# A change to a kernel

A Trainium2 kernel in raw Bass. Each change is traced through the code before it is run; then its result is given, and at the end why.

## The inputs

The reference program's inputs, by name, type and shape:

~~~text
L0_attn_x: float32 [16, 256, 128]
L0_attn_Wq: float32 [128, 128]
L0_attn_Wk: float32 [128, 128]
L0_attn_Wv: float32 [128, 128]
L0_attn_Wo: float32 [128, 128]
L0_ffn_Wr: float32 [8, 128]
L0_ffn_A: float32 [8, 64, 128]
L0_ffn_Bw: float32 [8, 128, 64]
L1_attn_Wq: float32 [128, 128]
L1_attn_Wk: float32 [128, 128]
L1_attn_Wv: float32 [128, 256]
L1_attn_Wg: float32 [128, 256]
L1_attn_Wo: float32 [256, 128]
L1_attn_gn_weight: float32 [64]
L1_ffn_Wqkv: float32 [6, 128, 3072]
L1_ffn_q_scale: float32 [6, 64]
L1_ffn_k_scale: float32 [6, 64]
L1_ffn_Wo: float32 [6, 1024, 128]
L1_ffn_ln_g: float32 [6, 128]
L1_ffn_ln_b: float32 [6, 128]
L1_ffn_W1: float32 [6, 128, 682]
L1_ffn_b1: float32 [6, 682]
L1_ffn_W2: float32 [6, 341, 128]
L1_ffn_b2: float32 [6, 128]
~~~

## The kernel

This version passes the check below. Parts that the changes do not touch are left out, as marked.

~~~python
from contextlib import ExitStack
import numpy as np
import concourse.bass as bass
from concourse import mybir
F32 = mybir.dt.float32
BF16 = mybir.dt.bfloat16
ALU = mybir.AluOpType
ACT = mybir.ActivationFunctionType
AX = mybir.AxisListType.X
P = 128
B, T, D = 16, 256, 128
PAD = 40
TILES = T // P
NEG = -1e30
EPS = 1e-5
CH = 512
NCH = B * T // CH
BEHIND = 2
PER = CH // T
# ... lines 20 to 23 left out
RH, RK, RV = 4, 32, 64
DEPTH, WH, WD, WIN = 6, 16, 64, 32
INNER = WH * WD
HALF = 8
STEPS = TILES * (WH // HALF)
NPAIR = HALF // 2
NWIN = P // WIN
MLP = 341
MC, MG = 114, 3
# ... lines 33 to 38 left out
r_weighted r_scaled r_kmasked
r_gated r_turned r_took r_wo r_added r_ready
w_shifted0 w_shifted1 w_fused w_fused_taken0 w_fused_taken1 w_qk w_q_squared w_k_squared w_k_rotated w_q_rotated w_sums w_guarded
# ... lines 42 to 48 stand in the diff
def scoped(phase):
    def run(nc, sem, *args):
        with ExitStack() as stack:
            phase(nc, sem, lambda name, shape: stack.enter_context(nc.sbuf_tensor(name, shape, F32)), *args)
    return run
def program(nc, h, out):
    def sb(name, shape):
        return nc.alloc_sbuf_tensor(name, shape, F32)
    sems = {}
    def sem(name):
        if name not in sems:
            sems[name] = nc.alloc_semaphore(name)
        return sems[name]
# ... lines 62 to 68 stand in the diff
    banks = nc.alloc_psum_tensor("banks", [P, 8, 512], F32)
    a_w = sb("a_w", [P, 4, P])
    a_hm = sb("a_hm", [P, 4])
# ... lines 72 to 85 left out
    w_qk = sb("w_qk", [P, 2 * INNER])
    w_v = sb("w_v", [P, WH // 2, P])
    w_o = sb("w_o", [P, WH // 2, P])
    w_base = sb("w_base", [P, 2 * TILES, 2 * WD])
    w_scl = sb("w_scl", [P, 2 * WD])
    w_tab = sb("w_tab", [P, 2 * TILES, 2 * WD])
    w_mask = sb("w_mask", [P, TILES, 2, P])
    m_w1 = sb("m_w1", [P, 2 * MG, MC])
    m_w2 = sb("m_w2", [MC, MG, P])
    m_col = sb("m_col", [P, 3 + 2 * MG])
    loaded = sem("loaded")
    n_loads = [0]
    with nc.Block() as block:
        @block.sync
        def _(sp):
            def load(dst, src):
# ... lines 102 to 116 left out
            sp.sem_inc(sem("m_residual"), NCH)
            sp.wait_ge(loaded, 16 * n_loads[0])
        @block.vector
        def _(dve):
# ... lines 121 to 123 left out
            nc.vector.memset(eps_col[:], EPS)
    layer_norm(nc, sem, 0, xT, norm, logv, mean_w, eps_col, banks)
    head_attention(nc, sem, xT, norm, banks, ident, a_w, a_hm, a_mask)
    layer_norm(nc, sem, 1, xT, norm, logv, mean_w, eps_col, banks)
    experts(nc, sem, xT, norm, banks, ident, e_wr, e_a, e_b, e_spread, e_before)
    layer_norm(nc, sem, 2, xT, norm, logv, mean_w, eps_col, banks)
    retention(nc, sem, xT, norm, logv, banks, ident, eps_col, r_w, r_wv, r_wg, r_wo, r_gn, r_tab, r_decay, r_hm)
    layer_norm(nc, sem, 3, xT, norm, logv, mean_w, eps_col, banks)
    kept = sb("kept", [P, B, T])
    moved = sem("moved")
# ... lines 134 to 140 stand in the diff
        def _(act):
            for b in range(0, B, PER):
# ... lines 143 to 150 stand in the diff
        def _(dve):
            for b in range(0, B, PER):
                nc.vector.tensor_tensor(kept[:, b:b + PER, :], kept[:, b:b + PER, :], xT[:, b:b + PER, PAD:PAD + T],
                                        ALU.add).then_inc(summed, 1)
        @block.sync
        def _(sp):
            for b in range(0, B, PER):
                sp.wait_ge(summed, b // PER + 1)
                sp.dma_start(out[:, b:b + PER, :], kept[:, b:b + PER, :]).then_inc(stored, 16)
            sp.wait_ge(stored, 16 * (B // PER))
def layer_norm(nc, sem, turn, xT, norm, logv, mean_w, eps_col, banks):
    mean_in, centred = sem("ln_mean"), sem("ln_centred")
    squared, var_in, logged = sem("ln_squared"), sem("ln_var"), sem("ln_logged")
    inverse, scaled = sem("ln_inverse"), sem("ln_scaled")
    done = NCH * turn
# ... lines 166 to 171 left out
    with nc.Block() as block:
        @block.tensor
        def _(pe):
            def variance(c):
                pe.wait_ge(squared, passed(done + c + 1))
                nc.tensor.matmul(banks[:, c, :], mean_w[:], chunk(logv, c), start=True, stop=True).then_inc(var_in, 1)
# ... lines 178 to 207 left out
def head_attention(nc, sem, sb, xT, norm, banks, ident, w, head_mask, mask):
# ... lines 209 to 222 left out
    S = {n: sem("a_" + n) for n in (
        "cleared xcopy proj qmasked vproj vtaken scored masked copied maxed centred0 centred1 exped turned "
        "taken valued logged inverse odone wo_done added").split()}
# ... lines 226 to 242 left out
    with nc.Block() as block:
# ... lines 244 to 249 left out
                pool.sem_inc(sem("gate"), 1)
# ... lines 251 to 268 left out
        def _(pe):
# ... lines 270 to 277 left out
                pe.sem_inc(sem("gate"), 1)
# ... lines 279 to 282 left out
            def iteration(j, k, b, n, live, more):
# ... lines 284 to 295 left out
                if live(0):
# ... lines 297 to 300 left out
                    pe.sem_inc(sem("gate"), 1)
                    for t in range(TILES):
                        for s in range(4):
                            rows = slice(32 * s, 32 * s + 32)
# ... lines 305 to 310 left out
                    pe.sem_inc(sem("gate"), 1)
                    if live(3):
                        pe.wait_ge(S["taken"], passed(n(3) * 3))
                        pe.sem_inc(sem("gate"), 1)
                    turn(0)
                    turn(1)
                if live(3):
# ... lines 318 to 322 left out
                        pe.sem_inc(sem("gate"), 1)
                        nc.tensor.matmul(banks[:, 6 + k3, :], zeros[:, 0:64].bitcast(BF16), zeros[:].bitcast(BF16),
                                         start=True, stop=False)
                    pe.sem_inc(sem("gate"), 1)
                    for t in range(TILES):
                        for add_up in range(2):
                            for s in range(4):
                                cols = slice(32 * j3, 32 * j3 + 32)
                                stationary = ones[:, cols] if add_up else v[k3][:, t, s, cols]
                                lo = T * add_up + P * t
# ... lines 333 to 339 left out
                    pe.sem_inc(sem("gate"), 1)
# ... lines 341 to 345 left out
                    pe.sem_inc(sem("gate"), 1)
# ... lines 347 to 353 left out
        def _(dve):
# ... lines 355 to 358 left out
            def add(b, k):
                dve.wait_ge(S["wo_done"], passed(b + 1))
                rows = xT[:, bass.ds(b, 1), PAD:PAD + T].rearrange("p b t -> p (b t)")
# ... lines 362 to 395 left out
        def _(act):
            nc.scalar.preload_act_table_set("natural_log_exp_and_others")
            def take_queries_keys(b, k):
                act.wait_ge(S["proj"], passed(b + 1))
                nc.scalar.activation(kT[k][:], banks[:, 7 - k, T:2 * T], ACT.Copy)
                for r in range(ROUNDS):
                    last = nc.scalar.activation(qm[k][:, r, :], banks[:, 7 - k, 0:T], ACT.Copy,
                                                scale=head_mask[:, r:r + 1])
# ... lines 404 to 410 left out
            def invert(b, k):
                act.wait_ge(S["valued"], passed(b * ROUNDS))
                nc.scalar.activation(rtotal[:], banks[:, 6 + k, T:2 * T], ACT.Ln).then_inc(S["logged"], 1)
                act.wait_ge(S["logged"], passed(b))
                nc.scalar.activation(rtotal[:], rtotal[:], ACT.Exp, scale=-1.0).then_inc(S["inverse"], 1)
# ... lines 416 to 450 left out
def experts(nc, sem, sb, xT, norm, banks, ident, wr, ea, eb, spread, before):
# ... lines 452 to 464 left out
    gated, mixed, made, applied, added = (sem("e_gated"), sem("e_mixed"), sem("e_made"), sem("e_applied"),
                                          sem("e_added"))
    steps = [0]
    with nc.Block() as block:
# ... lines 469 to 495 left out
        def _(dve):
# ... lines 497 to 520 left out
            with dve.Fori(0, B // 2) as i:
# ... lines 522 to 531 left out
                for k in range(2):
                    b = i * 2 + k
                    dve.wait_ge(applied, passed(b + 1))
                    rows = xT[:, bass.ds(b, 1), PAD:PAD + T].rearrange("p b t -> p (b t)")
# ... lines 536 to 541 left out
def retention(nc, sem, sb, xT, norm, spare, banks, ident, eps_col, w, wv, wg, wo, gn, tab, decay, head_mask):
# ... lines 543 to 553 left out
    power = sb("r_power", [P, TILES * RH])
# ... lines 555 to 557 left out
    squared, sums, ssum, inv = sem("r_squared"), sem("r_sums"), sem("r_ssum"), sem("r_inv")
    weighted, scaled = sem("r_weighted"), sem("r_scaled")
    gated, turned, took, wo_done, added = sem("r_gated"), sem("r_turned"), sem("r_took"), sem("r_wo"), sem("r_added")
    ready, kmasked = sem("r_ready"), sem("r_kmasked")
# ... lines 562 to 569 left out
    with nc.Block() as block:
# ... lines 571 to 577 left out
                    pool.sem_inc(sem("gate"), 1)
# ... lines 579 to 656 left out
        def _(dve):
            def iteration(i, k, live):
# ... lines 659 to 695 left out
                if live(2):
                    dve.wait_ge(wo_done, passed(i - 1))
                    rows = xT[:, bass.ds(i - 2, 1), PAD:PAD + T].rearrange("p b t -> p (b t)")
# ... lines 699 to 701 left out
        def _(act):
            def iteration(i, k, live):
                if live(0):
# ... lines 705 to 709 left out
                    nc.scalar.activation(v[k][:].rearrange("p t n -> p (t n)"), banks[:, 2, :], ACT.Copy)\
                        .then_inc(vgtaken, 1)
                if live(1):
                    act.wait_ge(summed, passed(i))
                    act.wait_ge(ssum, passed(i - 1))
                    nc.scalar.activation(osq[:].rearrange("p h d -> p (h d)"), banks[:, 7, :], ACT.Square)\
                        .then_inc(squared, 1)
                if live(2):
                    act.wait_ge(turned, passed(i - 1))
# ... lines 719 to 726 stand in the diff
    wvo = sb("w_vo", [P, WH, P])
    sq = sb("w_sq", [P, 2, HALF, WD])
    t1 = [sb(f"w_t1{i}", [P, 2 * HALF * WD]) for i in range(2)]
# ... lines 730 to 735 left out
    us = [sb(f"w_us{j}", [P, NWIN, 2, P]) for j in range(STEPS)]
# ... lines 737 to 744 left out
    def slot(buf, i, rows=P):
        return buf[0:rows, i * CH:(i + 1) * CH]
# ... lines 747 to 763 stand in the diff
        def one(j, seq, live, last=False):
            iteration(j, seq, lambda lag: layer * N + seq * STEPS + (j - lag + 1), live, last)
        for j in range(STEPS):
            one(j, 0, lambda lag: lag <= j)
        with eng.Fori(1, B - 1) as seq:
            for j in range(STEPS):
                one(j, seq, lambda lag: True)
        for j in range(STEPS):
# ... lines 772 to 788 left out
    with nc.Block() as block:
        @block.sync
        def _(sp):
            with sp.Fori(0, DEPTH) as layer:
                sp.wait_ge(M["residual"], finished(layer, 0))
                sp.sem_inc(sem("gate"), 1)
                sp.wait_ge(S["u_made"], passed(layer * N * 2 + N))
                sp.sem_inc(sem("gate"), 1)
                for dst, name in ((w1, "m_w1"), (w2, "m_w2"), (col, "m_col")):
                    sp.dma_start(dst[:], h[name][bass.ds(layer, 1)].squeeze(0)).then_inc(S["mlp_weights"], 16)
                sp.wait_ge(S["u_made"], passed((layer + 1) * N * 2))
                sp.sem_inc(sem("gate"), 1)
                sp.wait_ge(S["tabled"], passed(layer + 1))
                sp.sem_inc(sem("gate"), 1)
                sp.wait_ge(M["residual"], finished(layer, 2))
                sp.sem_inc(sem("gate"), 1)
                load_window_weights(sp, S["weights"], h, (layer + 1) % DEPTH, wqk, wv, wo, scl)
        @block.gpsimd
        def _(pool):
# ... lines 808 to 819 stand in the diff
                        nc.gpsimd.tensor_copy(xm[k][rows, :].rearrange("p (b t) -> p b t", b=PER),
                                              xT[rows, bass.ds(c * PER, PER), PAD - back:PAD - back + T])\
# ... lines 822 to 827 stand in the diff
                        pool.wait_ge(S[name], passed(n(0) * 2))
                        v1 = t1[j % 2][:, i * C:(i + 1) * C].rearrange("p (h s d) -> p h s d", s=2, d=WD // 2)
                        v2 = t2[j % 2][:, i * C:(i + 1) * C].rearrange("p (h s d) -> p h s d", s=2, d=WD // 2)
                        nc.gpsimd.tensor_tensor(v1, v1, v2[:, :, ::-1, :], ALU.add).then_inc(S["added"], 1)
                    if live(0):
                        add(1, "k_rotated")
                    if live(2) and j2 < 2:
# ... lines 835 to 837 left out
                        pool.sem_inc(sem("gate"), 1)
                        nc.gpsimd.tensor_copy(edge[j2][:], us[j2][:, NWIN - 1]).then_inc(S["edged"], 1)
                    if live(0):
                        add(0, "q_rotated")
                        pool.wait_ge(S["rnorm"], passed(n(0)))
                        pool.wait_ge(S["added"], passed(n(0) * 2))
                        for i in range(2):
# ... lines 845 to 859 stand in the diff
        def _(pe):
            def fuse(turn, part):
                for par in range(2):
                    if part == 1:
                        pe.wait_ge(S["fused_taken0"], passed(turn * 2 + par + 1))
                        pe.sem_inc(sem("gate"), 1)
                    rows = slice(64 * par, 64 * par + 64)
                    for g in range(NPAIR):
                        last = nc.tensor.matmul(fused_bank(par)[:, g], wv[rows, part * NPAIR + g, :],
                                                wo[rows, part * NPAIR + g, :], start=True, stop=True)
# ... lines 870 to 891 stand in the diff
                        pe.wait_ge(M["normed"], passed(done + c + 1))
                    if not early:
                        pe.wait_ge(M["made"], passed((done + c) * MG + m - 1))
                    pe.sem_inc(sem("gate"), 1)
                    for vg in range(2):
                        last = nc.tensor.matmul(banks[0:MC, pair[vg], :], w1[:, 2 * m + vg, :], nm[k],
                                                start=True, stop=True)
# ... lines 899 to 906 stand in the diff
                        last = nc.tensor.matmul(banks[:, DOWN[k], :], w2[:, m, :], hid[k][m],
                                                start=(m == 0), stop=(m == MG - 1))
                    last.then_inc(M["down"], 1)
                def iteration(j, seq, n, live, final):
                    t, hh = j // 2, j % 2
                    j1, j3 = (j - 1) % STEPS, (j - 3) % STEPS
                    x = xs[t]
                    tail = not live(0)
                    def project(i):
                        nc.tensor.matmul(banks[:, i, :], x[:], wqk[:, i * INNER + hh * C:i * INNER + (hh + 1) * C],
                                         start=True, stop=True).then_inc(S["qk"], 1)
                    def turn(i):
                        pe.wait_ge(S["normed"], passed((n(1) - 1) * 2 + i + 1))
                        pe.sem_inc(sem("gate"), 1)
                        for g in range(NPAIR):
                            lo = i * C + g * P
# ... lines 923 to 925 left out
                    def values(a):
                        if live(1) or a:
                            pe.wait_ge(S["u_taken"], passed((n(0) - 1) * 2 + a))
                        pe.sem_inc(sem("gate"), 1)
                        for w in (2 * a, 2 * a + 1):
                            lo = (w - 2 * a) * 2 * P
# ... lines 932 to 942 left out
                        pe.sem_inc(sem("gate"), 1)
# ... lines 944 to 954 left out
                            pe.wait_ge(S["residual"], passed(tiles(layer, j, seq, 4)))
                        elif hv == 0:
                            pe.wait_ge(M["residual"], finished(layer, 0))
                        pe.sem_inc(sem("gate"), 1)
# ... lines 959 to 975 left out
                    def scores():
# ... lines 977 to 980 left out
                        pe.sem_inc(sem("gate"), 1)
                        tk, hk = j1 // 2, j1 % 2
                        for par in range(2):
                            rows = slice(64 * par, 64 * par + 64)
                            bank = banks[:, 5 + par, 0:2 * P].rearrange("p (a g r) -> p g a r", a=2, r=WIN)
                            for g in range(NPAIR):
                                for w in range(NWIN):
                                    lo = tk * P + WIN * w
# ... lines 989 to 994 left out
                    if live(0):
# ... lines 996 to 1000 left out
                        if hh == 0:
                            pe.wait_ge(S[f"shifted{t}"], passed((layer * (B + 1 - t) + seq) * 2 + 2))
                        pe.sem_inc(sem("gate"), 1)
                        project(1)
                    if tail and j == 1:
                        pe.wait_ge(S["mlp_weights"], layer * 48 + 48)
                        pe.wait_ge(S["u_taken"], passed((layer + 1) * N * 2))
                        up(0, 0, 0, True)
                    if live(1):
                        if live(4):
                            pe.wait_ge(S["p_taken"], passed(n(4)))
                        elif not live(2):
                            pe.wait_ge(M["residual"], finished(layer, 0))
                        turn(0)
                    if live(0):
                        if live(1):
# ... lines 1017 to 1024 stand in the diff
                        pe.wait_ge(S["y_taken"], passed(tiles(layer, j, seq, 4)))
                        pe.sem_inc(sem("gate"), 1)
                        nc.tensor.transpose(banks[:, 7, P:2 * P], ysb[:], ident[:]).then_inc(S["y_turned"], 1)
# ... lines 1028 to 1043 stand in the diff
                        apply_probabilities()
                    if tail and j == 1:
                        pe.wait_ge(S["centred"], passed((layer + 1) * N * 2))
# ... lines 1047 to 1057 stand in the diff
                up(NCH - 1, 1, 1)
                pe.wait_ge(S["weights"], layer * 64 + 128)
                pe.sem_inc(sem("gate"), 1)
                fuse(layer + 1, 0)
                up(NCH - 1, 1, 2)
                down(NCH - 2, 0)
                fuse(layer + 1, 1)
                down(NCH - 1, 1)
# ... lines 1066 to 1071 left out
        def _(dve):
            def tables():
                nc.vector.tensor_tensor(tab[:], base[:], scl[:].unsqueeze(1).broadcast_to([P, 2 * TILES, 2 * WD]),
                                        ALU.mult).then_inc(S["tabled"], 1)
            def take_fused(turn):
                for par in range(2):
                    dve.wait_ge(S["fused"], passed(turn * 4 + 2 + par + 1))
# ... lines 1079 to 1090 stand in the diff
                                                   scalar=b1(m, 0), in1=gel[m], op0=ALU.add, op1=ALU.mult)\
                        .then_inc(M["made"], 1)
                def add_chunk(c, k):
                    dve.wait_ge(M["down"], passed(done + c + 1))
                    rows = xT[:, bass.ds(c * PER, PER), PAD:PAD + T]
                    nc.vector.scalar_tensor_tensor(
                        out=rows, in0=banks[:, DOWN[k], :].rearrange("p (b t) -> p b t", b=PER),
                        scalar=col[:, 2:3], in1=rows, op0=ALU.add, op1=ALU.add).then_inc(M["residual"], 1)
                def iteration(j, seq, n, live, final):
                    t, j2 = j // 2, (j - 2) % STEPS
                    tail = not live(0)
# ... lines 1102 to 1108 left out
                    if live(2):
                        dve.wait_ge(S["scored"], passed(n(2)))
                        score = banks[:, 5:7, 0:2 * P].rearrange("p b (a n) -> p b a n", a=2)
                        nc.vector.tensor_tensor(score, score, mask[:, j2 // 2].unsqueeze(1).broadcast_to([P, 2, 2, P]),
                                                ALU.add).then_inc(S["masked"], 1)
# ... lines 1114 to 1120 left out
                        for par in range(2):
                            nc.vector.tensor_tensor(
                                pr[j2 % 2][:, :, par * NPAIR:(par + 1) * NPAIR].rearrange("p a g r -> p g a r"),
                                heads[:, par], mx[j2 % 2][:, par * NPAIR:(par + 1) * NPAIR].unsqueeze(2).unsqueeze(3)
                                .broadcast_to([P, NPAIR, 2, WIN]), ALU.subtract).then_inc(S["centred"], 1)
                    if live(0):
                        dve.wait_ge(S["k_squared"], passed(n(0)))
                        if live(2):
                            dve.wait_ge(S["turned"], passed(n(2) * 2))
# ... lines 1130 to 1137 stand in the diff
                        rows = xT[:, bass.ds(seq - 1, 1), lo:lo + P].rearrange("p b t -> p (b t)")
                        nc.vector.tensor_tensor(rows, rows, banks[:, 7, P:2 * P], ALU.add).then_inc(S["residual"], 1)
                    if live(0):
                        nc.vector.tensor_reduce(ss[j % 2][:], sq[:].rearrange("p a h d -> p (a h) d"), AX, ALU.add)\
                            .then_inc(S["sums"], 1)
                    if live(2):
# ... lines 1144 to 1153 stand in the diff
                        hidden(0, 0, 2)
# ... lines 1155 to 1162 stand in the diff
                pairs(dve, chunk)
                hidden(NCH - 1, 1, 0)
                hidden(NCH - 1, 1, 1)
                hidden(NCH - 1, 1, 2)
                add_chunk(NCH - 2, 0)
# ... lines 1168 to 1170 left out
                add_chunk(NCH - 1, 1)
# ... lines 1172 to 1177 left out
        def _(act):
            def take_fused(turn):
                for par in range(2):
                    act.wait_ge(S["fused"], passed(turn * 4 + par + 1))
                    nc.scalar.activation(fused_weights(par, 0), fused_bank(par), ACT.Copy).then_inc(S["fused_taken0"], 1)
# ... lines 1183 to 1198 stand in the diff
                        act.wait_ge(M["made"], passed((done + c - 1) * MG + m + 1))
                    nc.scalar.activation(gel[m], banks[0:MC, UP[(k + m) % 2][1], :], ACT.Gelu, bias=b1(m, 1))\
                        .then_inc(M["gelued"], 1)
                def shift(t, seq):
                    src = xT[:, bass.ds(seq, 1), :].rearrange("p b t -> p (b t)")
                    lo = PAD + t * P
# ... lines 1205 to 1216 stand in the diff
                    def values(a):
                        act.wait_ge(S["u_made"], passed((n(0) - 1) * 2 + a + 1))
                        if a == 1 and j < 2 and live(4):
                            act.wait_ge(S["edged"], passed(layer * 2 * B + seq * 2 + j - 1))
                        nc.scalar.activation(us[j][:, 2 * a:2 * a + 2].rearrange("p w a n -> p (w a n)"),
                                             banks[:, 2, :], ACT.Copy).then_inc(S["u_taken"], 1)
# ... lines 1223 to 1236 left out
                    def take_keys():
                        hk, lo = j1 % 2, WIN + (j1 // 2) * P
                        act.wait_ge(S["turned"], passed(n(1) * 2))
                        nc.scalar.activation(kT[:, hk * NPAIR:(hk + 1) * NPAIR, lo:lo + P],
                                             banks[:, 4, :].rearrange("p (g k) -> p g k", k=P), ACT.Copy)\
                            .then_inc(S["k_turned"], 1)
                    def take_probabilities():
                        act.wait_ge(S["p_turned"], passed(n(3)))
                        nc.scalar.activation(prT[:].rearrange("p g q -> p (g q)"), banks[:, 3, :], ACT.Copy)\
                            .then_inc(S["p_taken"], 1)
                    def exponential():
# ... lines 1248 to 1270 stand in the diff
                        act.wait_ge(S["guarded"], passed(n(0)))
                        nc.scalar.activation(lg[:], lg[:], ACT.Ln, scale=65536.0, bias=floor[:, 1:2])\
                            .then_inc(S["logged"], 1)
                        act.wait_ge(S["logged"], passed(n(0)))
                        nc.scalar.activation(rn[j % 2][:], lg[:], ACT.Exp, scale=-0.5).then_inc(S["rnorm"], 1)
                    if live(2):
                        act.wait_ge(S["totalled"], passed(n(2)))
                        nc.scalar.activation(tot[j2 % 2][:], tot[j2 % 2][:], ACT.Ln).then_inc(S["total_logged"], 1)
                        act.wait_ge(S["total_logged"], passed(n(2)))
                        nc.scalar.activation(rl[j2 % 2][:], tot[j2 % 2][:], ACT.Exp, scale=-1.0).then_inc(S["inverse"], 1)
                    if live(0) and j % 2 == 0:
                        if live(1):
                            act.wait_ge(S["u_made"], passed(n(1) * 2))
                        if live(STEPS):
                            act.wait_ge(M["residual"], finished(layer, 0))
                        if j == 0:
# ... lines 1287 to 1306 stand in the diff
                        gelu(0, 0, 2, True)
                act.wait_ge(S["ready"], passed(3))
                act.wait_ge(M["residual"], passed(layer * NCH + 1))
# ... lines 1310 to 1320 stand in the diff
                take_fused(layer + 1)
                gelu(NCH - 1, 1, 2)
# ... lines 1323 to 1325 left out
def load_window_weights(sp, weights, h, layer, wqk, wv, wo, scl):
    def of(name):
        return h[name][bass.ds(layer, 1)] if not isinstance(layer, int) else h[name][layer:layer + 1]
    sp.dma_start(wqk[:], of("w_qk").squeeze(0)).then_inc(weights, 16)
    sp.dma_start(wv[:], of("w_v").squeeze(0)).then_inc(weights, 16)
    sp.dma_start(wo[:], of("w_o").squeeze(0)).then_inc(weights, 16)
    sp.dma_start(scl[:], of("w_scl").broadcast_to([P, 2 * WD])).then_inc(weights, 16)
def arranged(x, **w):
# ... lines 1334 to 1356 left out
    both = np.stack([cos, sin], 1)
# ... lines 1358 to 1366 left out
    power = ((pos - T // 2) / f(WIN // 2)).astype(f)
    scale = ((half + f(0.4 * WD)) / f(1.4 * WD)).astype(f)[None] ** power[:, None]
    cos, sin = np.cos(ang), np.sin(ang)
    tab = np.stack([np.stack([np.concatenate([cos * m, cos * m], 1) for m in (scale * f(8 * 256), 256 / scale)], 1),
# ... lines 1371 to 1386 left out
    t["m_w1"] = groups(h["L1_ffn_W1"])
    w2 = h["L1_ffn_W2"]
    w2 = np.concatenate([w2, np.zeros((DEPTH, MG * MC - MLP, D), w2.dtype)], 1)
# ... lines 1390 to 1405 left out
~~~

## The check

Each version is built for the chip and then run in the instruction-level simulator with its race detector on. The run must end, and the outputs must be finite and agree with the reference within bounds. A version can fail by a data race, a semaphore race, a deadlock, NaN or inf, wrong values, a read of memory that it has not written, or a refusal by the build. The simulator fills memory that was never written with NaN and refuses most reads of bytes that still belong to an earlier tile.

## Change 1, to the kernel above

~~~diff
--- before.py
+++ after.py
@@ -42,7 +42,7 @@
 w_logged w_rnorm w_added w_normed w_turned w_q_turned w_k_turned w_u_made w_u_taken w_edged w_scored w_masked w_maxed
 w_centred w_exped w_totalled w_total_logged w_inverse w_weighted w_p_turned w_p_taken w_valued w_y_taken w_y_turned w_residual
 w_ready w_tabled
-m_early m_shifted m_centred m_squared m_var m_logged m_inverse m_scaled m_normed m_up m_gelued m_made m_down m_residual
+m_shifted m_xturned m_binned m_merged m_varied m_inverse m_applied m_nturned m_normed m_up m_gelued m_made m_down m_residual
 """.split()
 def passed(count):
     return count + 1
@@ -62,7 +62,6 @@
     xT = sb("xT", [P, B + 1, PAD + T])
     ident = sb("ident", [P, P])
     mean_w = sb("mean_w", [P, P])
-    centre_w = sb("centre_w", [P, P])
     norm = sb("norm", [P, B * T])
     logv = sb("logv", [P, B * T])
     eps_col = sb("eps_col", [P, 1])
@@ -134,7 +133,6 @@
     with nc.Block() as block:
         @block.vector
         def _(dve):
-            nc.vector.tensor_tensor(centre_w[:], ident[:], mean_w[:], ALU.subtract)
             for b in range(0, B, PER):
                 nc.vector.tensor_copy(kept[:, b:b + PER, :], xT[:, b:b + PER, PAD:PAD + T]).then_inc(moved, 1)
         @block.scalar
@@ -143,8 +141,7 @@
                 act.wait_ge(moved, b // PER + 1)
                 nc.scalar.activation(xT[:, b:b + PER, PAD:PAD + T],
                                      norm[:, b * T:(b + PER) * T].rearrange("p (b t) -> p b t", b=PER), ACT.Copy)
-    layers(nc, sem, h, xT, norm, logv, banks, ident, mean_w, centre_w, eps_col, w_qk, w_v, w_o, w_base, w_scl, w_tab,
-           w_mask, m_w1, m_w2, m_col)
+    layers(nc, sem, h, xT, norm, logv, banks, ident, w_qk, w_v, w_o, w_base, w_scl, w_tab, w_mask, m_w1, m_w2, m_col)
     stored, summed = sem("stored"), sem("summed")
     with nc.Block() as block:
         @block.vector
@@ -719,8 +716,7 @@
                     nc.scalar.activation(oT[:].rearrange("p c t -> p (c t)"), banks[:, 0, :], ACT.Copy).then_inc(took, 1)
             pipeline(act, iteration)
 @scoped
-def layers(nc, sem, sb, h, xT, spare0, spare1, banks, ident, mean_w, centre_w, eps_col, wqk, wv, wo, base, scl, tab,
-           mask, w1, w2, col):
+def layers(nc, sem, sb, h, xT, spare0, spare1, banks, ident, wqk, wv, wo, base, scl, tab, mask, w1, w2, col):
     N = B * STEPS
     LAG = 4
     xs = [sb(f"w_xs{t}", [P, P]) for t in range(TILES)]
@@ -747,17 +743,23 @@
     xm = [slot(spare0, k) for k in range(2)]
     hid = [[slot(spare0, 2 + k * MG + m, MC) for m in range(MG)] for k in range(2)]
     gel = [slot(spare1, m, MC) for m in range(MG)]
-    squares, logs, scales = (slot(spare1, MG + i) for i in range(3))
+    turned_back = slot(spare1, MG)
+    bins = sb("m_bins", [P, PER * TILES, 6])
+    moments = sb("m_moments", [P, PER * TILES, 2])
+    spread = sb("m_spread", [P, PER * TILES])
+    inverse = sb("m_inverse_std", [P, PER * TILES])
+    power = sb("m_power", [P, PER * TILES])
     nm = [slot(spare1, MG + 3 + k) for k in range(2)]
     S = {n: sem("w_" + n) for n in (
         "weights mlp_weights shifted0 shifted1 fused fused_taken0 fused_taken1 qk q_squared k_squared k_rotated q_rotated sums "
         "guarded logged rnorm added normed turned q_turned k_turned u_made u_taken edged scored masked maxed centred "
         "exped totalled total_logged inverse weighted p_turned p_taken valued y_taken y_turned residual ready tabled").split()}
     M = {n: sem("m_" + n) for n in (
-        "early shifted centred squared var logged inverse scaled normed up gelued made down residual").split()}
+        "shifted xturned binned merged varied inverse applied nturned normed up gelued made down residual").split()}
     C = HALF * WD
     UP = ((2, 4), (5, 6))
-    XC, VAR, DOWN = 0, 1, (3, 7)
+    TM, FM, DOWN = 0, 1, (3, 7)
+    TOKENS = PER * TILES
     def tiles(layer, j, seq, lag):
         return layer * TILES * B + seq * TILES + (j - lag + 1) // 2
     def pipeline(eng, layer, iteration):
@@ -808,12 +810,13 @@
             nc.gpsimd.memset(kT[:, :, 0:WIN], 0.0).then_inc(S["ready"], 1)
             nc.gpsimd.memset(floor[:, 0:1], -1e-24).then_inc(S["ready"], 1)
             nc.gpsimd.memset(floor[:, 1:2], 65536.0 * 1e-24).then_inc(S["ready"], 1)
-            pool.wait_ge(S["ready"], passed(3))
+            nc.gpsimd.memset(power[:], -0.5).then_inc(S["ready"], 1)
+            pool.wait_ge(S["ready"], passed(4))
             pool.sem_inc(sem("gate"), 1)
             def one_layer(layer):
                 def shift_chunk(c, k):
                     pool.wait_ge(S["residual"], passed(layer * B * TILES + 2 * TILES * (c + 1)))
-                    pool.wait_ge(M["centred"], passed(layer * NCH + c - 1))
+                    pool.wait_ge(M["xturned"], passed(layer * NCH + c - 1))
                     pool.sem_inc(sem("gate"), 1)
                     made = (layer * (NCH - 2) + c - 2) * 2
                     for rows, back in ((slice(0, 64), 0), (slice(64, P), 1)):
@@ -822,6 +825,10 @@
                             .then_inc(M["shifted"], 1)
                         pool.wait_ge(M["shifted"], passed(made + 1 + back))
                         pool.sem_inc(sem("gate"), 1)
+                def invert(c):
+                    pool.wait_ge(M["varied"], passed(layer * NCH + c + 1))
+                    pool.sem_inc(sem("gate"), 1)
+                    nc.gpsimd.tensor_tensor(inverse[:], spread[:], power[:], ALU.pow).then_inc(M["inverse"], 1)
                 def iteration(j, seq, n, live, final):
                     j2 = (j - 2) % STEPS
                     def add(i, name):
@@ -845,15 +852,20 @@
                             v1 = t1[j % 2][:, i * C:(i + 1) * C].rearrange("p (h d) -> p h d", d=WD)
                             nc.gpsimd.tensor_tensor(v1, v1, rn[j % 2][:, i * HALF:(i + 1) * HALF].unsqueeze(2)
                                                     .broadcast_to([P, HALF, WD]), ALU.mult).then_inc(S["normed"], 1)
+                    if not live(0) and j == 0:
+                        invert(0)
                     if live(2):
                         pool.wait_ge(S["inverse"], passed(n(2)))
                         p = pr[j % 2]
                         nc.gpsimd.tensor_tensor(p[:], p[:], rl[j % 2][:].unsqueeze(1).unsqueeze(3)
                                                 .broadcast_to([P, 2, HALF, WIN]), ALU.mult).then_inc(S["weighted"], 1)
+                    if not live(0) and j == 1:
+                        invert(1)
                 pipeline(pool, layer, iteration)
                 with pool.Fori(1, NCH // 2) as i:
                     for k in range(2):
                         shift_chunk(i * 2 + k, k)
+                        invert(i * 2 + k)
             with pool.Fori(0, DEPTH) as layer:
                 one_layer(layer)
         @block.tensor
@@ -870,22 +882,37 @@
                     last.then_inc(S["fused"], 1)
             def one_layer(layer):
                 done = layer * NCH
-                def centre(c, k, early=False):
-                    if early:
-                        pe.wait_ge(M["early"], passed((layer * 2 + c) * 2 + 2))
-                    else:
-                        pe.wait_ge(M["shifted"], passed((layer * (NCH - 2) + c - 2) * 2 + 2))
-                    if early and c == 0:
+                def turn_early(c):
+                    pe.wait_ge(S["residual"], passed(layer * B * TILES + PER * TILES * (c + 1)))
+                    if c == 0:
                         pe.wait_ge(S["k_rotated"], passed((layer + 1) * N * 2))
                         pe.wait_ge(S["q_rotated"], passed((layer + 1) * N * 2))
                     else:
-                        pe.wait_ge(M["scaled"], passed(done + c))
+                        pe.wait_ge(M["applied"], passed(done + c))
+                        pe.wait_ge(M["normed"], passed(done + c))
                     pe.sem_inc(sem("gate"), 1)
-                    nc.tensor.matmul(banks[:, XC, :], centre_w[:], xm[k], start=True, stop=True).then_inc(M["centred"], 1)
-                def variance(c):
-                    pe.wait_ge(M["squared"], passed(done + c + 1))
+                    for i in range(TOKENS):
+                        lo = PAD + i % TILES * P
+                        for rows, back in ((slice(0, 64), 0), (slice(64, P), 1)):
+                            last = nc.tensor.transpose(banks[:, (TM, FM)[back], i * 64:(i + 1) * 64],
+                                                       xT[rows, c * PER + i // TILES, lo - back:lo - back + P],
+                                                       ident[rows, rows])
+                    last.then_inc(M["xturned"], 1)
+                def turn_stream(c, k):
+                    pe.wait_ge(M["shifted"], passed((layer * (NCH - 2) + c - 2) * 2 + 2))
+                    pe.wait_ge(M["applied"], passed(done + c))
                     pe.sem_inc(sem("gate"), 1)
-                    nc.tensor.matmul(banks[:, VAR, :], mean_w[:], squares, start=True, stop=True).then_inc(M["var"], 1)
+                    for i in range(TOKENS):
+                        last = nc.tensor.transpose(banks[:, TM, i * P:(i + 1) * P], xm[k][:, i * P:(i + 1) * P], ident[:])
+                    last.then_inc(M["xturned"], 1)
+                def turn_back(c):
+                    pe.wait_ge(M["normed"], passed(done + c))
+                    pe.wait_ge(M["applied"], passed(done + c + 1))
+                    pe.sem_inc(sem("gate"), 1)
+                    for i in range(TOKENS):
+                        last = nc.tensor.transpose(banks[:, FM, i * P:(i + 1) * P], turned_back[:, i * P:(i + 1) * P],
+                                                   ident[:])
+                    last.then_inc(M["nturned"], 1)
                 def up(c, k, m, early=False):
                     pair = UP[(k + m) % 2]
                     if m == 0:
@@ -899,8 +926,6 @@
                     last.then_inc(M["up"], 1)
                 def down(c, k):
                     pe.wait_ge(M["residual"], finished(layer, c - 1))
-                    if k == 1:
-                        pe.wait_ge(S["residual"], passed((layer + 1) * B * TILES))
                     for m in range(MG):
                         pe.wait_ge(M["made"], passed((done + c) * MG + m + 1))
                         pe.sem_inc(sem("gate"), 1)
@@ -1017,8 +1042,6 @@
                             pe.wait_ge(S["q_rotated"], passed((n(0) - 1) * 2))
                         pe.sem_inc(sem("gate"), 1)
                         project(0)
-                    if tail and j == 0:
-                        variance(0)
                     if live(1):
                         turn(1)
                     if live(4) and j % 2 == 1:
@@ -1028,16 +1051,18 @@
                     if live(3):
                         turn_probabilities()
                     if tail and j == 1:
-                        centre(1, 1, True)
+                        turn_early(1)
                     if tail and j == 2:
-                        variance(1)
+                        turn_back(1)
                         up(0, 0, 2)
                     if live(0):
                         values(0)
                     if live(1):
                         scores()
                     if final and j == STEPS - 1:
-                        centre(0, 0, True)
+                        turn_early(0)
+                    if tail and j == 0:
+                        turn_back(0)
                     if live(0):
                         values(1)
                     if live(3):
@@ -1047,11 +1072,11 @@
                         up(0, 0, 1, True)
                 pipeline(pe, layer, iteration)
                 def chunk(c, k):
-                    centre(c + 1, 1 - k)
+                    turn_stream(c + 1, 1 - k)
                     up(c, k, 0)
-                    variance(c + 1)
                     up(c, k, 1)
                     up(c, k, 2)
+                    turn_back(c + 1)
                     down(c - 1, 1 - k)
                 pairs(pe, chunk)
                 up(NCH - 1, 1, 0)
@@ -1079,12 +1104,27 @@
                     nc.vector.tensor_copy(fused_weights(par, 1), fused_bank(par)).then_inc(S["fused_taken1"], 1)
             def one_layer(layer):
                 done = layer * NCH
-                def normalise(c, k):
+                def tokens(i, early):
+                    if early:
+                        return banks[:, TM:FM + 1, i * 64:(i + 1) * 64]
+                    return banks[:, TM, i * P:(i + 1) * P].rearrange("p (s d) -> p s d", s=2)
+                def measure(c, early=False):
+                    dve.wait_ge(M["xturned"], passed(done + c + 1))
+                    for i in range(TOKENS):
+                        nc.vector.bn_stats(bins[:, i, :], tokens(i, early)).then_inc(M["binned"], 1)
+                    dve.wait_ge(M["binned"], passed((done + c + 1) * TOKENS))
+                    dve.sem_inc(sem("gate"), 1)
+                    for i in range(TOKENS):
+                        nc.vector.bn_aggr(moments[:, i, :], bins[:, i, :]).then_inc(M["merged"], 1)
+                    dve.wait_ge(M["merged"], passed((done + c + 1) * TOKENS))
+                    nc.vector.tensor_scalar(spread[:], moments[:, :, 1], EPS, None, ALU.add).then_inc(M["varied"], 1)
+                def apply(c, early=False):
                     dve.wait_ge(M["inverse"], passed(done + c + 1))
-                    nc.vector.tensor_tensor(nm[k], banks[:, XC, :], scales, ALU.mult).then_inc(M["scaled"], 1)
-                    dve.wait_ge(M["scaled"], passed(done + c + 1))
-                    nc.vector.tensor_scalar(nm[k], nm[k], col[:, 0:1], col[:, 1:2], ALU.mult, ALU.add)\
-                        .then_inc(M["normed"], 1)
+                    dve.wait_ge(M["nturned"], passed(done + c))
+                    for i in range(TOKENS):
+                        last = nc.vector.tensor_scalar(turned_back[:, i * P:(i + 1) * P].rearrange("p (s d) -> p s d", s=2),
+                                                       tokens(i, early), moments[:, i, 0:1], inverse[:, i:i + 1], ALU.subtract, ALU.mult)
+                    last.then_inc(M["applied"], 1)
                 def hidden(c, k, m):
                     dve.wait_ge(M["gelued"], passed((done + c) * MG + m + 1))
                     nc.vector.scalar_tensor_tensor(out=hid[k][m], in0=banks[0:MC, UP[(k + m) % 2][0], :],
@@ -1130,8 +1170,10 @@
                         rotate(1, "k_rotated")
                         dve.wait_ge(S["q_squared"], passed(n(0)))
                         rotate(0, "q_rotated")
+                    if tail and j == 0:
+                        apply(0, True)
                     if tail and j == 2:
-                        normalise(1, 1)
+                        apply(1, True)
                     if live(4) and j % 2 == 1:
                         dve.wait_ge(S["y_turned"], passed(tiles(layer, j, seq, 4)))
                         lo = PAD + (j // 2) * P
@@ -1144,10 +1186,10 @@
                         dve.wait_ge(S["exped"], passed(n(2)))
                         nc.vector.tensor_reduce(tot[j2 % 2][:], pr[j2 % 2][:].rearrange("p a h r -> p h a r"),
                                                 mybir.AxisListType.XY, ALU.add).then_inc(S["totalled"], 1)
-                    if tail and j == 0:
-                        dve.wait_ge(S["mlp_weights"], layer * 48 + 48)
-                        normalise(0, 0)
+                    if final and j == STEPS - 1:
+                        measure(0, True)
                     if tail and j == 1:
+                        measure(1, True)
                         hidden(0, 0, 0)
                         hidden(0, 0, 1)
                     if tail and j == 3:
@@ -1155,8 +1197,9 @@
                 dve.wait_ge(S["tabled"], passed(layer + 1))
                 pipeline(dve, layer, iteration)
                 def chunk(c, k):
+                    measure(c + 1)
                     hidden(c, k, 0)
-                    normalise(c + 1, 1 - k)
+                    apply(c + 1)
                     hidden(c, k, 1)
                     hidden(c, k, 2)
                     add_chunk(c - 1, 1 - k)
@@ -1183,16 +1226,10 @@
             def one_layer(layer):
                 done = layer * NCH
                 nc.scalar.preload_act_table_set("natural_log_exp_and_others")
-                def square(c):
-                    act.wait_ge(M["centred"], passed(done + c + 1))
-                    nc.scalar.activation(squares, banks[:, XC, :], ACT.Square).then_inc(M["squared"], 1)
-                def invert(c, load=True):
-                    if load:
-                        nc.scalar.preload_act_table_set("natural_log_exp_and_others")
-                    act.wait_ge(M["var"], passed(done + c + 1))
-                    nc.scalar.activation(logs, banks[:, VAR, :], ACT.Ln, bias=eps_col[:]).then_inc(M["logged"], 1)
-                    act.wait_ge(M["logged"], passed(done + c + 1))
-                    nc.scalar.activation(scales, logs, ACT.Exp, scale=-0.5).then_inc(M["inverse"], 1)
+                def finish(c, k):
+                    act.wait_ge(M["nturned"], passed(done + c + 1))
+                    nc.scalar.activation(nm[k], banks[:, FM, :], ACT.Identity, scale=col[:, 0:1], bias=col[:, 1:2])\
+                        .then_inc(M["normed"], 1)
                 def gelu(c, k, m, early=False):
                     act.wait_ge(M["up"], passed((done + c) * MG + m + 1))
                     if not early:
@@ -1205,12 +1242,6 @@
                     for rows, back in ((slice(0, 64), 0), (slice(64, P), 1)):
                         nc.scalar.activation(xs[t][rows, :], src[rows, lo - back:lo - back + P], ACT.Copy)\
                             .then_inc(S[f"shifted{t}"], 1)
-                def shift_chunk(c):
-                    act.wait_ge(S["residual"], passed(layer * B * TILES + 2 * TILES * (c + 1)))
-                    for rows, back in ((slice(0, 64), 0), (slice(64, P), 1)):
-                        nc.scalar.activation(xm[c][rows, :].rearrange("p (b t) -> p b t", b=PER),
-                                             xT[rows, c * PER:(c + 1) * PER, PAD - back:PAD - back + T], ACT.Copy)\
-                            .then_inc(M["early"], 1)
                 def iteration(j, seq, n, live, final):
                     j1, j2 = (j - 1) % STEPS, (j - 2) % STEPS
                     tail = not live(0)
@@ -1248,23 +1279,14 @@
                         act.wait_ge(S["centred"], passed(n(2) * 2))
                         p = pr[j2 % 2][:].rearrange("p a h r -> p (a h r)")
                         nc.scalar.activation(p, p, ACT.Exp).then_inc(S["exped"], 1)
-                    if tail:
-                        if live(2):
-                            exponential()
-                        if j == 0:
-                            invert(0, False)
-                        if live(1):
-                            take_keys()
-                        if live(3):
-                            take_probabilities()
-                    else:
-                        if live(1):
-                            take_keys()
-                        if live(3):
-                            take_probabilities()
+                    if live(1):
+                        take_keys()
+                    if live(3):
+                        take_probabilities()
+                    if live(0):
                         values(0)
-                        if live(2):
-                            exponential()
+                    if live(2):
+                        exponential()
                     if live(0):
                         act.wait_ge(S["sums"], passed(n(0)))
                         nc.scalar.activation(lg[:], ss[j % 2][:], ACT.Relu, bias=floor[:, 0:1]).then_inc(S["guarded"], 1)
@@ -1287,20 +1309,17 @@
                             shift(1, seq)
                         else:
                             shift(0, seq + 1)
-                    if final and j in (1, 2):
-                        shift_chunk(j - 1)
-                    if final and j == STEPS - 1:
-                        square(0)
                     if live(0):
                         values(1)
+                    if tail and j == 0:
+                        act.wait_ge(S["mlp_weights"], layer * 48 + 48)
+                        finish(0, 0)
                     if tail and j == 2:
-                        invert(1)
+                        finish(1, 1)
                     if live(3) and j % 2 == 0:
                         act.wait_ge(S["valued"], passed(n(3)))
                         nc.scalar.activation(ysb[:], banks[:, 7, 0:P], ACT.Copy).then_inc(S["y_taken"], 1)
                     if tail and j == 1:
-                        square(1)
-                        act.wait_ge(S["mlp_weights"], layer * 48 + 48)
                         gelu(0, 0, 0, True)
                         gelu(0, 0, 1, True)
                     if tail and j == 3:
@@ -1310,11 +1329,10 @@
                 shift(0, 0)
                 pipeline(act, layer, iteration)
                 def chunk(c, k):
-                    square(c + 1)
                     gelu(c, k, 0)
-                    invert(c + 1)
                     gelu(c, k, 1)
                     gelu(c, k, 2)
+                    finish(c + 1, 1 - k)
                 pairs(act, chunk)
                 gelu(NCH - 1, 1, 0)
                 gelu(NCH - 1, 1, 1)
~~~

### Trace

1. Hunks in order.
- Name list and `M`: `early centred squared var logged scaled` leave; `xturned binned merged varied applied nturned` enter (14 before, 14 after).
- `centre_w` goes, with its writer and arguments.
- `layers`: `turned_back` = spare1 slot 3; new `bins`, `moments`, `spread`, `inverse`, `power`; `TM, FM` = banks 0, 1.
- Pool: fourth `ready` memset; `shift_chunk` waits on `xturned`; new `invert`.
- PE: `turn_early`, `turn_stream`, `turn_back` replace `centre`, `variance`; `down` loses its `S["residual"]` wait.
- DVE: `measure`, `apply` replace `normalise`; the `mlp_weights` wait goes.
- ACT: `finish` replaces `square`, `invert`, `shift_chunk`; the tail order changes.

2. Names. The list and `M` hold the same 14 names, so every new semaphore gets the same start as its neighbours. PE uses `xturned`, `nturned`; DVE `binned`, `merged`, `varied`, `applied`; Pool `inverse`; ACT `normed`. Each has one incrementing engine. `ready`: base 1, four memsets, so Pool waits for 5 and `power` is written before its read. ACT still waits `passed(3)` = 4, met after the third Pool memset; the order asked is for `kT` and `floor`, which are the first three. `power` is used by Pool alone.

3. Space. `centre_w` frees 512 B per partition; the additions are 96+32+16+16+16 B. The total shrinks.

4. Shapes. PER=2, TILES=2, TOKENS=4, STEPS=4, NCH=8. `turn_early` stationary is `xT[rows, b, 128 cols]`, [64,128], with `ident[rows, rows]` [64,64] at the same start partition, output [128,64]. i=0..3 fill columns 0..255 of both banks. Could two row tiles collide in one bank? Rows 0-63 always write TM and rows 64-127 always FM (`(TM, FM)[back]`), so the row-tile rule of the Trainium skill's PSUM page is kept. The shift lives in `lo - back`, with lo=40 giving column 39, in the pad, as the old copy did.
 `tokens(i, True)` is [P,2,64]: channels 0-63 from bank 0, 64-127 from bank 1. The stream form splits 128 columns alike. `turned_back` block i is token by channel; `turn_back` yields channel by token in columns i*128, matching b-major `nm`.

5. Values. Old: (x-mean)*exp(-0.5 ln(var+eps)), then col0, col1. New: var + EPS, `pow` -0.5, `ALU.subtract, ALU.mult` with per-token scalars, then `ACT.Identity` with `scale=col[:, 0:1], bias=col[:, 1:2]`. func(scale*in+bias) agrees. The base of the power is positive. `bn_stats` is given a 3-D input of 128 elements and six outputs, `bn_aggr` six to two; the Trainium skill does not state their shape rules. All operands of Pool's `pow` are SBUF, so the no-PSUM rule holds.

6. Banks 0 and 1 at the start. Last user is the final projection. `turn_early(0)` waits `k_rotated` and `q_rotated` at `(layer + 1) * N * 2`; DVE rotates only after ACT's `k_squared` and `q_squared`. Both banks are free, and no `project` follows in the tail.
 `turn_back(0)` writes FM after `applied` done+1, so after DVE's early read. `turn_early(1)` writes both after `applied` done+1 and `normed` done+1 (DVE and ACT reads). `turn_back(1)` waits `normed` done+1, `applied` done+2. Closed.

7. Stream, middle trip c=3. `turn_stream(4)` writes TM after `applied` done+4, i.e. chunk 3 applied. `turn_back(4)` writes FM after `normed` done+4 (chunk 3 finished) and `applied` done+5. DVE reads only TM in this form. No shared bank.
 `shift_chunk(4)` refills `xm[0]` after `xturned` done+3, chunk 2's turn. For c=2 it waits done+1, which covers the earlier layer.

8. Small buffers. `bins` is read after the `binned` wait, `moments` after `merged`. `spread` of c+1 is written after `apply(c)`, which waited `inverse` c+1, so Pool has read it. `inverse` for c+1 is written after `varied`; that stands behind `xturned` c+1, whose turn waited `applied` for c. `turned_back` is rewritten after `nturned` done+c. In the stream, `nm[1-k]` by `finish(c+1)` follows `gelu(c,k,2)`, whose `up` is later in PE order than every `up(c-1)`; the tensor page says matmuls complete in program order. All ordered.

9. Removed waits. DVE reads `col` in `hidden` without `mlp_weights`. Its `gelued` wait is behind ACT's `act.wait_ge(S["mlp_weights"], ...)` in tail j=0: ordered by the chain.
 `down(1, 1)` writes bank 7. DVE's last read there is the tail j=3 residual add. `down` waits `made` for chunk 1, incremented by DVE instructions issued after that add, and the Trainium skill's tensor page gives ACT/DVE as strict FIFO. ACT's read of bank 7 ends with `y_taken`, awaited before the last `transpose` into bank 7. Ordered.

10. Hang, final j=3. PE reaches `turn_early(0)` after both projections, turn and scores; DVE's rotations need only those and squares. DVE then does totals and `measure(0)`; Pool's weighting there needs ACT's inverse, which follows totals.
 Tail j=0: Pool `invert(0)` needs `varied`, sent already. DVE `apply(0)` needs it and comes before `totalled`. ACT does keys, probabilities, exponential, then waits `totalled` (DVE after `apply`), then `finish(0, 0)`. PE `turn_back(0)` needs only `applied`; then `apply_probabilities`, then ACT's `ysb`. No cycle.

11. Tail j=1. PE `up(0,0,0)` needs `normed` from ACT tail j=0. Then y transpose, probabilities, `turn_early(1)`, then `up(0,0,1)`. DVE: scores, y add, totals, `measure(1)`, then `hidden`. ACT's exponential and logs come before its gelus, and need nothing after `measure(1)`. Pool weights, then `invert(1)`.
 Tail j=2: PE probabilities need Pool's j=1 weighting, placed before `invert(1)`. `apply(1)` then `turn_back(1)`, then `finish(1, 1)`, with ACT's `take_probabilities` ahead of it. `up(0,0,2)` needs `made` from j=1. Closed.

12. Stream order. DVE: `measure(c+1)`, `hidden 0`, `apply(c+1)`. PE: `turn_stream`, three ups, `turn_back`. `up 2` needs `hidden 0` only. ACT `finish(c+1)` after three gelus, which need only ups and the previous chunk's `made`. Pool `shift_chunk(c+1)` waits `xturned` of chunk c-1, then `invert(c+1)`. Last: c=6 finishes chunk 7, which `up(7,1,0)` awaits. No cycle.

13. Reads of `xT`. `turn_early(c)` waits `residual` for 4 or 8 tiles, batches 0-3. `add_chunk(0)` and `add_chunk(1)` come behind `down`, later on PE. The left-out lines for `fused_bank` cannot be checked; reads of banks 0 and 1 for chunk 7 end before `up(7,1,0)` in any case, through `normed`.

14. No fault was found. The riskiest access is the early DVE read of both banks 0 and 1, closed by `pe.wait_ge(M["applied"], ...)` in `turn_back` and `turn_early`. The remaining doubt is the 3-D `bn_stats` operand at the build or in its values. The forecast is a pass.

Verdict before the run: it passes the check (chance of passing: 77 in 100).

### Result

The version passed the check. It also gave the right result on a Trainium2 chip.

## Why change 1 passed

A near version failed with a data race:

~~~text
PsumBankConflict: PSUM bank conflict (core 0): PE WRITE(banks) and the earlier PE WRITE(banks) both use PSUM bank 0, partitions 0-31, and nothing orders them: the earlier instruction is PE instruction #7949 and engine PE is only synchronized with PE instructions through #7903. PSUM collision: two Tensor Engine matmuls from different row tiles (stationary operands at SBUF partitions 0 and 64, tiling mode 64x128) write the same PSUM bank quadrant (partitions 0-127 and 0-127) without ordering. The PE array runs different row tiles of one tiling mode concurrently; on trn2 this is NRT error 1004 (PSUM_COLLISION) at 4 or more fp32 columns per matmul and silently wrong sums at 1-2 columns.
[cut]
~~~

From that version to this one:

~~~diff
--- before.py
+++ after.py
@@ -853,4 +853,6 @@
                             nc.gpsimd.tensor_tensor(v1, v1, rn[j % 2][:, i * HALF:(i + 1) * HALF].unsqueeze(2)
                                                     .broadcast_to([P, HALF, WD]), ALU.mult).then_inc(S["normed"], 1)
+                    if not live(0) and j == 0:
+                        invert(0)
                     if live(2):
                         pool.wait_ge(S["inverse"], passed(n(2)))
@@ -858,6 +860,6 @@
                         nc.gpsimd.tensor_tensor(p[:], p[:], rl[j % 2][:].unsqueeze(1).unsqueeze(3)
                                                 .broadcast_to([P, 2, HALF, WIN]), ALU.mult).then_inc(S["weighted"], 1)
-                    if not live(0) and j < 2:
-                        invert(j)
+                    if not live(0) and j == 1:
+                        invert(1)
                 pipeline(pool, layer, iteration)
                 with pool.Fori(1, NCH // 2) as i:
@@ -888,9 +890,10 @@
                     else:
                         pe.wait_ge(M["applied"], passed(done + c))
+                        pe.wait_ge(M["normed"], passed(done + c))
                     pe.sem_inc(sem("gate"), 1)
                     for i in range(TOKENS):
                         lo = PAD + i % TILES * P
                         for rows, back in ((slice(0, 64), 0), (slice(64, P), 1)):
-                            last = nc.tensor.transpose(banks[:, TM, i * P + back * 64:i * P + back * 64 + 64],
+                            last = nc.tensor.transpose(banks[:, (TM, FM)[back], i * 64:(i + 1) * 64],
                                                        xT[rows, c * PER + i // TILES, lo - back:lo - back + P],
                                                        ident[rows, rows])
@@ -1102,19 +1105,24 @@
             def one_layer(layer):
                 done = layer * NCH
-                def measure(c):
+                def tokens(i, early):
+                    if early:
+                        return banks[:, TM:FM + 1, i * 64:(i + 1) * 64]
+                    return banks[:, TM, i * P:(i + 1) * P].rearrange("p (s d) -> p s d", s=2)
+                def measure(c, early=False):
                     dve.wait_ge(M["xturned"], passed(done + c + 1))
                     for i in range(TOKENS):
-                        nc.vector.bn_stats(bins[:, i, :], banks[:, TM, i * P:(i + 1) * P]).then_inc(M["binned"], 1)
+                        nc.vector.bn_stats(bins[:, i, :], tokens(i, early)).then_inc(M["binned"], 1)
                     dve.wait_ge(M["binned"], passed((done + c + 1) * TOKENS))
+                    dve.sem_inc(sem("gate"), 1)
                     for i in range(TOKENS):
                         nc.vector.bn_aggr(moments[:, i, :], bins[:, i, :]).then_inc(M["merged"], 1)
                     dve.wait_ge(M["merged"], passed((done + c + 1) * TOKENS))
                     nc.vector.tensor_scalar(spread[:], moments[:, :, 1], EPS, None, ALU.add).then_inc(M["varied"], 1)
-                def apply(c):
+                def apply(c, early=False):
                     dve.wait_ge(M["inverse"], passed(done + c + 1))
                     dve.wait_ge(M["nturned"], passed(done + c))
                     for i in range(TOKENS):
-                        last = nc.vector.tensor_scalar(turned_back[:, i * P:(i + 1) * P], banks[:, TM, i * P:(i + 1) * P],
-                                                       moments[:, i, 0:1], inverse[:, i:i + 1], ALU.subtract, ALU.mult)
+                        last = nc.vector.tensor_scalar(turned_back[:, i * P:(i + 1) * P].rearrange("p (s d) -> p s d", s=2),
+                                                       tokens(i, early), moments[:, i, 0:1], inverse[:, i:i + 1], ALU.subtract, ALU.mult)
                     last.then_inc(M["applied"], 1)
                 def hidden(c, k, m):
@@ -1164,7 +1172,7 @@
                         rotate(0, "q_rotated")
                     if tail and j == 0:
-                        apply(0)
+                        apply(0, True)
                     if tail and j == 2:
-                        apply(1)
+                        apply(1, True)
                     if live(4) and j % 2 == 1:
                         dve.wait_ge(S["y_turned"], passed(tiles(layer, j, seq, 4)))
@@ -1180,7 +1188,7 @@
                                                 mybir.AxisListType.XY, ALU.add).then_inc(S["totalled"], 1)
                     if final and j == STEPS - 1:
-                        measure(0)
+                        measure(0, True)
                     if tail and j == 1:
-                        measure(1)
+                        measure(1, True)
                         hidden(0, 0, 0)
                         hidden(0, 0, 1)
~~~

The weak place is `turn_early`, whose transposes alternate between stationary rows 0-63 and 64-127. The PE array runs such row tiles concurrently, so they may not write one PSUM bank quadrant unordered. The message and the PSUM page both state this rule. `banks[:, (TM, FM)[back], i * 64:(i + 1) * 64]` sends the halves to banks 0 and 1.

The near version wrote both halves into `TM`, at `i * P + back * 64`. Its message names bank 0 and stationary operands at partitions 0 and 64. Disjoint columns did not help, because the collision is counted by bank and quadrant.

Two more changes go with the split. `tokens(i, early)` reads both banks as 128 channels. `turn_early(1)` now also overwrites `FM`, which ACT's `finish(0, 0)` reads, so `pe.wait_ge(M["normed"], passed(done + c))` was added.

The diff also moves `invert(0)` ahead of Pool's weighting. In the old order Pool waited for `S["inverse"]`, ACT for `totalled`, and DVE stood in `apply(0)` waiting for `M["inverse"]`, which Pool sent only later. That is a cycle by the printed code; its hang was not run, since the bank conflict was reported.

The trace in hindsight. The forecast was right. Step 4 decided it, with the row-tile rule; step 6 closed the new use of bank 1, and step 10 the tail order.

Step 10 has two false words. "`turn_back(0)` needs only `applied`": it also waits `M["normed"]` at `passed(done + 0)`, met by the base of 1 in layer 0 and by the chunks of earlier layers after it. "rotations need only those and squares": DVE also waits `S["turned"]` at `passed(n(2) * 2)`, which earlier PE turns supply. Neither closes a cycle.

The pass settles the doubt of steps 5 and 14 about the 3-D `bn_stats` operand, at the build and on the chip. Step 13 named the unseen `fused_bank` lines; step 12 rests on the left-out `pairs`.

To carry over. When transposes or matmuls of one tiling mode take stationary operands from different row halves and nothing orders them, check that the halves do not write one PSUM bank quadrant; where a half is moved to another bank, recheck every reader of the bank newly used and the waits before it is overwritten.
